# Normalised causal attention block with residual and low-rank feed-forward, 32 batches

A Trainium2 kernel in raw Bass, and a series of changes to it. Each change is traced through the code, then its result is given.

The kernel runs 32 batches as a software pipeline: `first` fills it, static steps 2 to 7 and 28 and a register loop over 8 to 27 run `step`, and `last` drains it. PE computes row-maximum scores, softmax scores, the product with V, projections and transposes into PSUM tensors such as `pv_bank`, `bank6`, `bank7` and the score banks. ACT applies `exp` and copies results out of PSUM, DVE does row maxima, division and residual sums, Pool masks and normalises, and SP moves rows. In each step PE finishes groups 2 and 3 of the preceding batch in `pv_bank` and starts groups 0 and 1 of the current one in `bank7`. Engines are ordered only by semaphores, whose counts mostly follow the batch number; static steps carry more waits than the loop, which relies on earlier waits of the same engine.

## The inputs

The reference program's inputs, by name, type and shape:

~~~text
L0_attn_x: float32 [32, 256, 128]
L0_attn_ln_w: float32 [128]
L0_attn_ln_b: float32 [128]
L0_attn_wq: float32 [16, 128, 8]
L0_attn_wk: float32 [16, 128, 8]
L0_attn_wv: float32 [16, 128, 8]
L0_attn_wo: float32 [128, 128]
L0_ffn_W: float32 [128, 128]
L0_ffn_b: float32 [128]
L0_ffn_lora_down: float32 [4, 100]
L0_ffn_lora_up: float32 [50, 4]
L0_ffn_down_aux: float32 [100, 128]
L0_ffn_up_aux: float32 [128, 50]
~~~

## The kernel

This version passes the check below. Parts that the changes do not touch are left out, as marked.

~~~python
from contextlib import ExitStack
import concourse.bass as bass
from concourse import mybir
F32 = mybir.dt.float32
BF16 = mybir.dt.bfloat16
ALU = mybir.AluOpType
ACT = mybir.ActivationFunctionType
AX = mybir.AxisListType
P = 128
BATCHES, SEQ, D = 32, 256, 128
HEADS = 16
HD = D // HEADS
NB = SEQ // P
PARTS = 3
PART_ROWS = PARTS * HD
SPLIT_ROWS = PARTS * PART_ROWS
MAX_PARTS = 2
SCORE_ROWS = SPLIT_ROWS + MAX_PARTS
GROUP = 4
GROUPS = HEADS // GROUP
HALF = HEADS // 2
HALVES = HEADS // HALF
VW = P // GROUP
SUB = VW // 2
VBLOCK = VW + SUB
PW = SEQ + P
EPS = 1e-5
SCALE = float(HD) ** -0.5
RING = 4
STEP_FROM, LOOP_FROM, LOOP_TO, STEP_TO = 2, 8, 28, 29
RANK, DDIM, UDIM = 4, 100, 50
NORMS = 3
Q_SCALE = 2.0 ** -72
RUN = 3
FIRST_XR = 2
Q_MASK = [2.0 ** 70, 2.0 ** -5, 2.0 ** -80]
K_MASK = [0.0, -(2.0 ** -94), -(2.0 ** -19)]
K_AFTER = -(2.0 ** 56)
UNITS = 12
SCORE_BANKS = 3
SCORE_BANK = [0, 1, 2] * 4 + [0, 1, 2, 1]
def last_in_bank(h):
    g = h - 1
    while SCORE_BANK[g % HEADS] != SCORE_BANK[h]:
        g -= 1
    return g
def head(slot):
    return slot // HALF * HALF + 2 * (slot % GROUP) + slot % HALF // GROUP
class Iteration:
    def __init__(self, eng, base, u, cache):
        self.eng, self.base, self.u, self.cache = eng, base, u, cache
        self.static = isinstance(base, int)
    def runs(self, offset):
        return not self.static or 0 <= self.base + self.u + offset < BATCHES
    def follows(self, offset):
        return self.runs(offset) and (not self.static or self.base + self.u + offset > 0)
    def batch(self, offset):
        return self.base + (self.u + offset)
    def ring(self, offset):
        return ((self.base if self.static else LOOP_FROM) + self.u + offset) % RING
    def done(self, offset, per=1, extra=0):
        c = self.u + offset + 1
        if self.static:
            return per * min(max(0, self.base + c), BATCHES + extra)
        if (c, per) not in self.cache:
            self.cache[c, per] = self.eng.snap((self.base + c) * per if per > 1 else self.base + c)
        return self.cache[c, per]
    def parity(self, offset):
        return ((self.base if self.static else LOOP_FROM) + self.u + offset) % 2
# ... lines 70 to 80 left out
def build(nc, x, ln_w, ln_b, wq, wk, wv, wo, w_t, bias, down_t, up_t, down_aux, up_aux_t, out):
    with ExitStack() as ctx:
        def sb(name, shape, dt=F32):
            return ctx.enter_context(nc.sbuf_tensor(name, shape, dt))
        def sem(name):
            return ctx.enter_context(nc.semaphore(name))
        def sems(name, n):
            return [sem(f"{name}{i}") for i in range(n)]
        def bank(name):
            return ctx.enter_context(nc.psum_tensor(name, [P, 512], F32))
# ... lines 91 to 139 left out
        q_rows = [nc.dram_tensor(f"q_rows{i}", [(PART_ROWS + MAX_PARTS) * HEADS, SEQ], BF16).ap() for i in range(2)]
        k_rows = [nc.dram_tensor(f"k_rows{i}", [(2 * PARTS - 1) * P, SEQ], BF16).ap() for i in range(2)]
# ... lines 142 to 178 left out
        N_CONST = 7
        N_MASKS = 4 + 2 * RUN
        EXPAND = 16 * 2 * PARTS
        STORES = 16 * 2
        MAX_ROWS = 16 * MAX_PARTS
        s_passed = {e: sem(f"waits_passed_{e}") for e in ("sp", "pool", "dve")}
        def alone(eng, name):
            eng.sem_inc(s_passed[name], 1)
        block = ctx.enter_context(nc.Block())
        def rows(dram, batch):
            return dram[bass.ds(batch, 1), :, :].rearrange("o (n p) d -> p (o n) d", p=P)
        Z_AT, F_AT = -6, -7
        def norms(it, o):
            return not it.static or 0 <= it.base + o < BATCHES - F_AT
        def turns(it, o):
            return it.done(o, 1, -F_AT)
        def columns(it, o):
            parts = [k for k, offset in enumerate((o, o + Z_AT, o + F_AT)) if it.runs(offset)]
            return slice(NB * parts[0], NB * parts[-1] + NB)
        def first_use(it, offset):
            return it.static and 0 <= it.base + offset < RING
        @block.sync
        def _(sp):
            def load_weights():
                for tile, dram in weights:
                    sp.dma_start(tile[:, :], dram[:, :]).then_inc(s_w, 16)
            def store_zero_rows():
                sp.wait_ge(s_zero, 1)
                for rows_of in q_rows:
                    sp.dma_start(rows_of[PARTS * P:, :], zero_rows[:, :]).then_inc(s_zero, 16)
            def load_xa(it, o):
                sp.wait_ge(s_xhat, it.done(o - RING))
                sp.wait_ge(s_xa, it.done(o - 1, 16))
                sp.dma_start(xa[it.ring(o)][:, :, :], rows(x, it.batch(o))).then_inc(s_xa, 16)
            def load_xr(it, o):
                used, landed = it.done(o - 2), it.done(o - 1, 16)
                sp.wait_ge(s_z, used)
                alone(sp, "sp")
                sp.wait_ge(s_xr, landed)
                sp.dma_start(xr[it.parity(o)][:, :, :], rows(x, it.batch(o))).then_inc(s_xr, 16)
# ... lines 219 to 230 left out
            def expand(it, o):
                if it.static:
                    sp.wait_ge(s_zero, 33)
                    if first_use(it, o):
                        sp.wait_ge(s_slot[it.base + o], 2)
                sp.wait_ge(s_score[HEADS - 1], it.done(o - RING))
                alone(sp, "sp")
                sp.wait_ge(s_expand[0], it.done(o - 1, EXPAND))
# ... lines 239 to 241 left out
                for half in range(HALVES):
# ... lines 243 to 247 left out
                    for turn in range(PARTS):
                        a, n = turn * PART_ROWS, PART_ROWS + (MAX_PARTS if turn == PARTS - 1 else 0)
                        sp.dma_start(qx[r][a:a + n, heads, :], q[0:n, heads, :]).then_inc(s_expand[half], 16)
                    if half == 0:
                        sp.wait_ge(s_stored, it.done(o, STORES))
                    for turn in range(PARTS):
                        a = turn * PART_ROWS
                        sp.dma_start(kx[r][a:a + PART_ROWS, heads, :],
                                     k[turn * HD:turn * HD + PART_ROWS, heads, :]).then_inc(s_expand[half], 16)
            def store_first_queries():
                sp.wait_ge(s_p3q, 1)
                sp.dma_start(q_rows[0][0:PARTS * P, :].rearrange("(i p) s -> p i s", p=P), parts[:, 0:PARTS, 0, :])\
                    .then_inc(s_q_stored, 16)
            def expand_first_queries(half):
                if half == 0:
                    sp.wait_ge(s_zero, 33)
# ... lines 264 to 267 left out
                for turn in range(PARTS):
                    a, n = turn * PART_ROWS, PART_ROWS + (MAX_PARTS if turn == PARTS - 1 else 0)
                    sp.dma_start(qx[0][a:a + n, heads, :], q[0:n, heads, :]).then_inc(s_expand[half], 16)
            def expand_first_keys_turn():
                sp.wait_ge(s_stored, STORES)
                a = (PARTS - 1) * PART_ROWS
                k = k_rows[0].rearrange("(r h) s -> r h s", h=HEADS)
                sp.dma_start(kx[0][a:a + PART_ROWS, 0:HALF, :], k[(PARTS - 1) * HD:(PARTS - 1) * HD + PART_ROWS, 0:HALF, :])\
                    .then_inc(s_expand[0], 16)
            def load_max_rows(it, o):
                sp.wait_ge(s_mT, it.done(o))
                for part in range(MAX_PARTS):
                    sp.dma_start(qx[it.ring(o)][SPLIT_ROWS + part:SPLIT_ROWS + part + 1, :, :],
                                 mT[part * HEADS:(part + 1) * HEADS, :]).then_inc(s_mrow, 16)
            def store_y(it, o):
                made, landed = it.done(o), it.done(o - 1, 16)
                sp.wait_ge(s_st, landed)
                alone(sp, "sp")
                sp.wait_ge(s_y, made)
                sp.dma_start(rows(out, it.batch(o)), y[it.parity(o)][:, :, :]).then_inc(s_st, 16)
# ... lines 288 to 306 left out
            def step(it):
                if it.runs(-4) and not (it.static and it.base - 4 < FIRST_XR):
                    load_xr(it, -4)
                if it.runs(0):
                    expand(it, 0)
                if it.follows(4):
                    load_xa(it, 4)
                if it.runs(-7):
                    store_y(it, -7)
                if it.runs(-1):
                    load_max_rows(it, -1)
                if it.runs(1):
                    store_parts(it, 1)
# ... lines 320 to 346 left out
            iterate(sp, first, step, last)
            sp.wait_ge(s_st, 16 * BATCHES)
        @block.gpsimd
        def _(pool):
# ... lines 351 to 377 left out
            def fill_v(slot):
                pool.memset(v_ext[slot][:, :, :, :], 0.0).then_inc(s_vfill, 1)
                pool.wait_ge(s_vfill, 2 * slot + 1)
                pool.memset(v_ext[slot][:, :, :, SUB + HD:SUB + HD + 1], 1.0).then_inc(s_vfill, 1)
            def rstd(it, o):
                p = it.parity(o)
# ... lines 384 to 395 left out
            def normalize(to, source, p, first, signal):
                for n in range(NB):
                    ins = pool.tensor_scalar(to[:, n, :], source[:, n, :], mv[p][:, first + n, 0:1],
                                             rs[p][:, first + n:first + n + 1], ALU.subtract, ALU.mult)
                ins.then_inc(signal, 1)
# ... lines 401 to 418 left out
            def third_parts(it, o):
                pool.wait_ge(s_p2, it.done(o))
                pool.tensor_tensor(parts[:, 2, :, :], rest[:, :, :], parts[:, 1, :, :], ALU.subtract).then_inc(s_p3, 1)
            def mask(it, o, group):
                pool.wait_ge(s_exp[GROUP * group + GROUP - 1], it.done(o))
                if not it.static:
                    alone(pool, "pool")
                t = probs[:, GROUP * group:GROUP * group + GROUP, :].rearrange("p h (c s) -> p (h c) s", s=SEQ)[:, :, 0:P]
                pool.affine_select(out=t, in_=t, compare_op=ALU.is_ge, fill=0.0, base=0,
                                   pattern=[[0, GROUP * NB], [1, P]], channel_multiplier=-1)\
                    .then_inc(s_mask[group], 1)
            def last_rstd(nth, o, of_f):
                k, turn = (2, o - F_AT) if of_f else (1, o - Z_AT)
# ... lines 432 to 437 left out
            def mask_last_heads(first, n):
                pool.wait_ge(s_exp[first + n - 1], BATCHES)
                t = probs[:, first:first + n, :].rearrange("p h (c s) -> p (h c) s", s=SEQ)[:, :, 0:P]
                pool.affine_select(out=t, in_=t, compare_op=ALU.is_ge, fill=0.0, base=0,
# ... lines 442 to 474 left out
            def step(it):
                if it.runs(-1):
                    mask(it, -1, 3)
                if it.runs(0):
                    mask(it, 0, 0)
                    mask(it, 0, 1)
                if it.runs(1):
                    split_maxima(it, 1)
                if it.runs(3):
                    third_parts(it, 3)
                if norms(it, 4):
                    rstd(it, 4)
                if it.runs(4):
                    normalize_x(it, 4)
                if it.runs(0):
                    mask(it, 0, 2)
# ... lines 491 to 509 left out
                mask_last_heads(HEADS - 1, 1)
                last_rstd(1, 29, True)
                last_rstd(2, 30, False)
                last_rstd(3, 30, True)
                last_rstd(4, 31, False)
                last_rstd(5, 31, True)
            iterate(pool, first, step, last)
        @block.scalar
        def _(act):
            def exp(it, o, h):
                act.wait_ge(s_score[h], it.done(o))
                if h % GROUP == 0 and (it.static or h in (8,)):
                    act.wait_ge(s_pv[h // GROUP], it.done(o - 1))
                act.activation(probs[:, h, 0:PW], score_bank[SCORE_BANK[h]][:, 0:PW], ACT.Exp, scale=SCALE / Q_SCALE)\
                    .then_inc(s_exp[h], 1)
            def copy_maxT(it, o):
                act.wait_ge(s_mTp, it.done(o))
                if it.static:
                    act.wait_ge(s_mrow, it.done(o - 1, MAX_ROWS))
                act.activation(mT[:, :], bank6[:, :].bitcast(BF16)[0:MAX_PARTS * HEADS, 0:SEQ], ACT.Copy)\
                    .then_inc(s_mT, 1)
            def copy_pv(it, o, half, bank=pv_bank):
                act.wait_ge(s_pv[2 * half + 1], it.done(o))
                if it.static:
                    act.wait_ge(s_ot[half], it.done(o - 1))
                act.activation(pv_s[half][:, :], bank[:, 0:SEQ], ACT.Copy).then_inc(s_pvs[half], 1)
            def first_parts(it, o):
                act.wait_ge(s_qk, it.done(o))
                act.wait_ge(s_q_stored, it.done(o - 1, 16))
                act.wait_ge(s_stored, it.done(o - 1, STORES))
                act.activation(parts[:, 0, :, :], bank6[:, :].rearrange("p (a s) -> p a s", a=2), ACT.Copy)\
                    .then_inc(s_p1, 1)
            def second_parts(it, o):
                act.wait_ge(s_rest, it.done(o))
                act.activation(parts[:, 1, :, :], rest[:, :, :], ACT.Copy).then_inc(s_p2, 1)
            def first_parts_half(which):
                act.wait_ge((s_q0, s_qk)[which], 1)
                act.activation(parts[:, 0, which, :], (score_bank[0], bank6)[which][:, 0:SEQ], ACT.Copy)\
                    .then_inc((s_p1q, s_p1)[which], 1)
            def second_parts_half(which):
                act.wait_ge((s_restq, s_rest)[which], 1)
                act.activation(parts[:, 1, which, :], rest[:, which, :], ACT.Copy).then_inc((s_p2q, s_p2)[which], 1)
            def store_first_keys():
                act.wait_ge(s_p3, 1)
                for first, n in ((0, PARTS), (PARTS, PARTS - 1)):
                    act.dma_start(k_rows[0][first * P:(first + n) * P, :].rearrange("(i p) s -> p i s", p=P),
                                  parts[:, 0:n, 1, :]).then_inc(s_stored, 16)
            def expand_first_keys(half):
                if half == 0:
                    act.wait_ge(s_slot[0], 2)
# ... lines 560 to 562 left out
                for turn in range(PARTS - (half == 0)):
                    a = turn * PART_ROWS
                    act.dma_start(kx[0][a:a + PART_ROWS, heads, :], k[turn * HD:turn * HD + PART_ROWS, heads, :])\
                        .then_inc(s_expand[half], 16)
            def fill_queries(slot):
                act.wait_ge(s_mask_made, N_MASKS)
                act.activation(qx[slot][64:P, :, :].rearrange("p h (n s) -> p (h n) s", s=P),
                               mask_q[64:P, :].rearrange("p (o s) -> p o s", o=1).to_broadcast([64, HEADS * NB, P]),
                               ACT.Copy).then_inc(s_slot[slot], 1)
            def fill_keys(slot):
                act.wait_ge(s_mask_made, N_MASKS)
                act.activation(kx[slot][64:P, :, :].rearrange("p h (n s) -> p (h n) s", s=P),
                               mask_k[64:P, :].rearrange("p (o s) -> p o s", o=1).to_broadcast([64, HEADS * NB, P]),
                               ACT.Copy).then_inc(s_slot[slot], 1)
            def copy_v(it, o):
                act.wait_ge(s_v, it.done(o))
                if it.static:
                    act.wait_ge(s_vfill, 2 * min(RING, it.base + o + 1))
                    act.wait_ge(s_pv[GROUPS - 1], it.done(o - RING))
                act.activation(v_ext[it.ring(o)][:, :, :, SUB:SUB + HD],
                               bank7[:, 0:SEQ].rearrange("p (n h e) -> p n h e", n=NB, h=HEADS), ACT.Copy)\
                    .then_inc(s_vx, 1)
            def scale_yT(it, o):
                act.wait_ge(s_xT, it.done(o))
# ... lines 587 to 591 left out
            def copy_attnT(it, o):
                act.wait_ge(s_aT, it.done(o))
                if it.static:
                    act.wait_ge(s_wo, it.done(o - 1))
                act.activation(attnT[:, :], bank7[:, 0:SEQ], ACT.Copy).then_inc(s_aTs, 1)
            def copy_zT(it, o):
                act.wait_ge(s_zT, it.done(o))
                if it.static:
                    act.wait_ge(s_ff, it.done(o - 1))
                act.activation(zT[:, :], bank6[:, 0:SEQ], ACT.Copy).then_inc(s_zTs, 1)
            def normalize_f(it, o, *made):
                act.wait_ge(*(made or (s_rs, turns(it, o - F_AT))))
                act.wait_ge(s_st, it.done(o - 2, 16))
                r = rs[it.parity(o - F_AT)]
# ... lines 606 to 609 left out
            def first(at):
# ... lines 611 to 666 left out
                exp(at, 1, 10)
                copy_v(at, 4)
                copy_maxT(at, 2)
                exp(at, 1, 11)
                exp(at, 1, 12)
                exp(at, 1, 13)
                scale_yT(at, 5)
                exp(at, 1, 14)
                copy_pv(at, 1, 0)
                exp(at, 1, 15)
                exp(at, 2, 0)
                copy_attnT(at, 0)
                exp(at, 2, 1)
                exp(at, 2, 2)
                exp(at, 2, 3)
                copy_zT(at, 0)
                exp(at, 2, 4)
                exp(at, 2, 5)
                exp(at, 2, 6)
                exp(at, 2, 7)
                first_parts(at, 5)
                exp(at, 2, 8)
                second_parts(at, 5)
                copy_pv(at, 1, 1)
                copy_maxT(at, 3)
                exp(at, 2, 9)
                exp(at, 2, 10)
            def step(it):
                if it.runs(0):
                    copy_pv(it, 0, 0, bank7)
                    exp(it, 0, 11)
                if it.runs(3):
                    copy_v(it, 3)
                if it.runs(0):
                    exp(it, 0, 12)
                    exp(it, 0, 13)
                    exp(it, 0, 14)
                    exp(it, 0, 15)
                if it.runs(1):
                    exp(it, 1, 0)
                if it.runs(-1):
                    copy_attnT(it, -1)
                if it.runs(1):
                    exp(it, 1, 1)
                    exp(it, 1, 2)
                    exp(it, 1, 3)
                if it.runs(4):
                    scale_yT(it, 4)
                if it.runs(1):
                    exp(it, 1, 4)
                    exp(it, 1, 5)
                if it.runs(-1):
                    copy_zT(it, -1)
                if it.runs(1):
                    exp(it, 1, 6)
                    exp(it, 1, 7)
                if it.runs(4):
                    first_parts(it, 4)
                if it.runs(1):
                    exp(it, 1, 8)
                if it.runs(4):
                    second_parts(it, 4)
                if it.runs(0):
                    copy_pv(it, 0, 1)
                if it.runs(2):
                    copy_maxT(it, 2)
                if it.runs(1):
                    exp(it, 1, 9)
                if it.runs(-3):
                    normalize_f(it, -3)
                if it.runs(1):
                    exp(it, 1, 10)
            def last(at):
                exp(at, 29, 11)
                copy_attnT(at, 28)
                exp(at, 29, 12)
                exp(at, 29, 13)
                exp(at, 29, 14)
                exp(at, 30, 0)
                exp(at, 29, 15)
                exp(at, 30, 1)
                exp(at, 30, 2)
                exp(at, 30, 3)
                copy_pv(at, 29, 0)
                exp(at, 30, 4)
                exp(at, 30, 5)
# ... lines 753 to 800 left out
        def _(dve):
# ... lines 802 to 808 left out
            def low_rank(stage):
                dve.wait_ge(s_low, stage + 1)
                if stage == 0:
                    dve.tensor_copy(bias_t[:, :], pv_bank[:, 0:D])
                    dve.tensor_copy(low1[:, :], pv_bank[0:RANK, D:2 * D]).then_inc(s_lowc, 1)
                elif stage == 1:
                    dve.tensor_copy(low2[:, :], pv_bank[0:UDIM, 0:D]).then_inc(s_lowc, 1)
                elif stage == 2:
                    dve.wait_ge(s_w, N_W)
                    dve.tensor_tensor(wd_s[:, :], pv_bank[:, 0:D], w_raw[:, :], ALU.add).then_inc(s_lowc, 1)
                    dve.wait_ge(s_const, N_CONST)
                    dve.wait_ge(s_lowc, 3)
                    dve.tensor_tensor(wi_s[:, :], wd_s[:, :], ident[:, :], ALU.add).then_inc(s_lowc, 1)
                elif stage == 3:
                    dve.tensor_copy(bias_s[:, :], pv_bank[:, D:2 * D])
                    dve.tensor_copy(wc_s[:, :], pv_bank[:, 0:D]).then_inc(s_lowc, 1)
                else:
                    dve.tensor_copy(wf_s[:, :], pv_bank[:, 0:D]).then_inc(s_lowc, 1)
            def scale_wq():
                dve.wait_ge(s_w1, N_W1)
                dve.tensor_scalar(wq_t[:, :], wq_s[:, :], Q_SCALE, None, ALU.mult).then_inc(s_wqt, 1)
            def fill_queries(slot):
                dve.wait_ge(s_mask_made, N_MASKS)
                dve.tensor_copy(qx[slot][64:P, :, :].rearrange("p h (n s) -> p (h n) s", s=P),
                                mask_q[64:P, :].rearrange("p (o s) -> p o s", o=1).to_broadcast([64, HEADS * NB, P]))\
                    .then_inc(s_slot[slot], 1)
            def fill_keys(slot):
                dve.wait_ge(s_mask_made, N_MASKS)
                dve.tensor_copy(kx[slot][64:P, :, :].rearrange("p h (n s) -> p (h n) s", s=P),
                                mask_k[64:P, :].rearrange("p (o s) -> p o s", o=1).to_broadcast([64, HEADS * NB, P]))\
                    .then_inc(s_slot[slot], 1)
# ... lines 840 to 847 left out
            def copy_attnT(it, o):
                dve.wait_ge(s_aT, it.done(o))
                dve.wait_ge(s_wo, it.done(o - 1))
                dve.tensor_copy(attnT[:, :], bank7[:, 0:SEQ]).then_inc(s_aTs, 1)
            def copy_zT(it, o):
                dve.wait_ge(s_zT, it.done(o))
                dve.wait_ge(s_ff, it.done(o - 1))
                dve.tensor_copy(zT[:, :], bank6[:, 0:SEQ]).then_inc(s_zTs, 1)
            def normalize_f(it, o, *made):
                dve.wait_ge(*(made or (s_rs, turns(it, o - F_AT))))
                dve.wait_ge(s_y, it.done(o - 1))
                dve.wait_ge(s_st, it.done(o - 2, 16))
# ... lines 860 to 887 left out
            def last_norm(nth, o, of_f):
# ... lines 889 to 891 left out
                dve.wait_ge(ready, o + 1)
                dve.wait_ge(s_mv, BATCHES - F_AT - 3)
                if nth > 1:
                    dve.wait_ge(s_lmv, nth - 1)
                for n in range(NB):
                    ins = dve.bn_stats(st[:, k * NB + n, :], source[:, n, :])
                ins.then_inc(s_lstat, 1)
                dve.wait_ge(s_rs, BATCHES - F_AT - 3)
                dve.wait_ge(s_f, BATCHES - 2)
                dve.wait_ge(s_y, turn - 2 + F_AT + 1)
                dve.wait_ge(s_lstat, nth)
# ... lines 903 to 917 left out
            def second_rest(it, o):
# ... lines 919 to 921 left out
                dve.tensor_tensor(rest[:, :, :], bank6[:, :].rearrange("p (a s) -> p a s", a=2),
                                  parts[:, 0, :, :], ALU.subtract).then_inc(s_rest, 1)
            def pvT(bank):
                return bank[:, 0:SEQ].rearrange("p (n c w) -> p n c w", n=NB, c=HALF)
            def reciprocals(it, o, half, bank=bank7):
                dve.wait_ge(s_ot[half], it.done(o))
                dve.reciprocal(rden[half][:, :, :], pvT(bank)[:, :, :, HD]).then_inc(s_rden[half], 1)
            def divide(it, o, half, bank=bank7):
                dve.wait_ge(s_rden[half], it.done(o))
                if it.static:
                    dve.wait_ge(s_aT, it.done(o - 1))
                if not it.static:
                    alone(dve, "dve")
                dve.tensor_tensor(attn[:, :, half * HALF * HD:(half + 1) * HALF * HD].rearrange("p n (c e) -> p n c e", c=HALF),
                                  pvT(bank)[:, :, :, 0:HD],
                                  rden[half][:, :, :].rearrange("p n (c o) -> p n c o", o=1).to_broadcast([P, NB, HALF, HD]),
                                  ALU.mult).then_inc(s_norm[half], 1)
            def rest_half(which):
                dve.wait_ge((s_p1q, s_p1)[which], 1)
                dve.tensor_tensor(rest[:, which, :], (score_bank[0], bank6)[which][:, 0:SEQ], parts[:, 0, which, :], ALU.subtract)\
                    .then_inc((s_restq, s_rest)[which], 1)
            def third_parts_half(which):
                dve.wait_ge((s_p2q, s_p2)[which], 1)
                dve.tensor_tensor(parts[:, 2, which, :], rest[:, which, :], parts[:, 1, which, :], ALU.subtract)\
                    .then_inc((s_p3q, s_p3)[which], 1)
            def residual(it, o):
# ... lines 948 to 951 left out
                dve.scalar_tensor_tensor(out=z[:, :, :], in0=xr[it.parity(o)][:, :, :], scalar=2.0,
                                         in1=bank7[:, 0:SEQ].rearrange("p (n d) -> p n d", n=NB),
                                         op0=ALU.mult, op1=ALU.add).then_inc(s_z, 1)
            def scale_ff(it, o, bank=bank7, made=()):
                dve.wait_ge(s_ff, it.done(o))
                dve.wait_ge(*(made or (s_rs, turns(it, o - Z_AT))))
                if it.static:
                    dve.wait_ge(s_y, it.done(o - 2))
# ... lines 960 to 1058 left out
            def step(it):
                if norms(it, 4):
                    norm_stats(it, 4)
                    norm_aggregate(it, 4)
                if it.runs(-1):
                    reciprocals(it, -1, 1)
                if it.runs(2):
                    row_max(it, 2, 0)
                    row_max(it, 2, 1)
                if it.runs(-1):
                    divide(it, -1, 1)
                if it.runs(2):
                    row_max(it, 2, 2)
                    row_max(it, 2, 3)
                if it.runs(-2):
                    scale_ff(it, -2)
                if it.runs(2):
                    row_max(it, 2, 4)
                    row_max(it, 2, 5)
                    row_max(it, 2, 6)
                if it.runs(-1):
                    residual(it, -1)
                if it.runs(2):
                    row_max(it, 2, 7)
                    row_max(it, 2, 8)
                if it.runs(0):
                    reciprocals(it, 0, 0)
                if it.runs(2):
                    row_max(it, 2, 9)
                    row_max(it, 2, 10)
                if it.runs(0):
                    divide(it, 0, 0)
                if it.runs(2):
                    row_max(it, 2, 11)
                if it.runs(4):
                    second_rest(it, 4)
# ... lines 1095 to 1146 left out
        def _(pe):
# ... lines 1148 to 1167 left out
            def bank_free(it, *users):
                for signal, offset in users:
                    if it.runs(offset):
                        pe.wait_ge(signal, it.done(offset))
                        return
            def max_scores(it, o, unit):
                q, k = qx[it.ring(o)], kx[it.ring(o)]
                quad, kind = unit // 3, unit % 3
                if unit % (UNITS // HALVES) == 0:
                    pe.wait_ge(s_expand[unit // (UNITS // HALVES)], it.done(o, EXPAND))
                pe.wait_ge(s_mread[(unit - 2) % UNITS], it.done(o if unit >= 2 else o - 1))
                b = max_bank[unit % 2]
                if kind == 0:
                    for g in range(GROUP):
                        h = quad * GROUP + g
                        ins = pe.matmul(b[:, g * P:g * P + P], q[:, h, 0:P], k[:, h, 0:P], start=True, stop=True)
                else:
                    for g in range(2):
                        h = quad * GROUP + 2 * (kind - 1) + g
                        pe.matmul(b[:, g * SEQ:g * SEQ + P], q[:, h, P:SEQ], k[:, h, P:SEQ], start=True, stop=True)
                        ins = pe.matmul(b[:, g * SEQ + P:g * SEQ + SEQ], q[0:SCORE_ROWS, h, P:SEQ],
                                        k[0:SCORE_ROWS, h, 0:P], start=True, stop=True)
                ins.then_inc(s_mscore[unit], 1)
            def scores(it, o, h):
                q, k, i = qx[it.ring(o)], kx[it.ring(o)], head(h)
                if h == 0:
                    pe.wait_ge(s_mrow, it.done(o, MAX_ROWS))
                last = last_in_bank(h)
                if it.static or h > 0:
                    pe.wait_ge(s_exp[last % HEADS], it.done(o if last >= 0 else o - 1))
                b = score_bank[SCORE_BANK[h]]
                pe.matmul(b[:, 0:SEQ], k[0:SCORE_ROWS, i, 0:P], q[0:SCORE_ROWS, i, :], start=True, stop=True)
                pe.matmul(b[:, SEQ:PW], k[0:SCORE_ROWS, i, P:SEQ], q[0:SCORE_ROWS, i, P:SEQ],
                          start=True, stop=True).then_inc(s_score[h], 1)
            def pv(it, o, group, bank=pv_bank):
                r, sub = it.ring(o), group % 2
                pe.wait_ge(s_mask[group], it.done(o))
                if it.static:
                    if it.base + o == 0:
                        pe.wait_ge(s_lowc, 6)
                if group == 0:
                    pe.wait_ge(s_vx, it.done(o))
                if sub == 0 and bank is pv_bank:
                    if it.static:
                        pe.wait_ge(s_pvs[0], it.done(o - 1 + group // 2))
                    pe.wait_ge(s_pvs[1], it.done(o - 1))
                window = slice(0, VW) if sub else slice(SUB, SUB + VW)
                for n in range(NB):
                    for g in range(GROUP):
                        h = GROUP * group + g
                        ins = pe.matmul(bank[VW * g:VW * g + VW, n * P:SEQ], v_ext[r][:, n, head(h), window],
                                        probs[:, h, 0:SEQ] if n == 0 else probs[:, h, SEQ:PW],
                                        start=(n == 0 and sub == 0), stop=(n == NB - 1 and sub == 1),
                                        skip_group_check=True)
                ins.then_inc(s_pv[group], 1)
            def transpose2(to, source, signal):
                for n in range(NB):
                    ins = pe.transpose(to[:, n * P:n * P + P], source(n), ident[:, :])
                ins.then_inc(signal, 1)
            def linear(to, source, weight, signal):
                for n in range(NB):
                    ins = pe.matmul(to[:, n * D:n * D + D], source[:, n * P:n * P + P], weight[:, :],
                                    start=True, stop=True)
                ins.then_inc(signal, 1)
            def pv_last_heads(first, n):
                pe.wait_ge(s_mask[GROUPS - 1], BATCHES + (first + n == HEADS))
                window = slice(0, VW)
                for b in range(NB):
                    for h in range(first, first + n):
                        g = h % GROUP
                        ins = pe.matmul(pv_bank[VW * g:VW * g + VW, b * P:SEQ], v_ext[(BATCHES - 1) % RING][:, b, head(h), window],
                                        probs[:, h, 0:SEQ] if b == 0 else probs[:, h, SEQ:PW],
                                        start=False, stop=b == NB - 1, skip_group_check=True)
                if first + n == HEADS:
                    ins.then_inc(s_pv[GROUPS - 1], 1)
            def pv_transpose(it, o, half, bank=bank7):
                pe.wait_ge(s_pvs[half], it.done(o))
                transpose2(bank, lambda n: pv_s[half][:, n * P:n * P + P], s_ot[half])
            def attn_transpose(it, o):
                if it.static:
                    pe.wait_ge(s_norm[0], it.done(o))
                if it.static:
                    pe.wait_ge(s_norm[1], it.done(o))
                transpose2(bank7, lambda n: attn[:, n, :], s_aT)
            def project(it, o):
                pe.wait_ge(s_aTs, it.done(o))
                linear(bank7, attnT, wo_s, s_wo)
            def z_transpose(it, o):
                if it.static:
                    pe.wait_ge(s_z, it.done(o))
                transpose2(bank6, lambda n: z[:, n, :], s_zT)
            def feed_forward(it, o, bank=bank7):
                if it.static:
                    pe.wait_ge(s_zTs, it.done(o))
                linear(bank, zT, wf_s, s_ff)
            def keep_busy(n):
                for _ in range(n):
                    pe.matmul(score_bank[1][:, :], ident_b[:, :],
                              ident_b[:, :].rearrange("p (o s) -> p o s", o=1).to_broadcast([P, GROUP, P]),
                              start=True, stop=True)
            def x_transpose(it, o):
                pe.wait_ge(s_xhat, it.done(o))
                transpose2(bank6, lambda n: xhat[:, n, :], s_xT)
# ... lines 1271 to 1277 left out
            def first_queries():
                pe.wait_ge(s_wqt, 1)
                pe.wait_ge(s_yT, 1)
                pe.matmul(score_bank[0][:, 0:SEQ], wq_t[:, :], yT[:, :], start=True, stop=True).then_inc(s_q0, 1)
            def first_keys():
                pe.wait_ge(s_yT, 1)
                pe.matmul(bank6[:, 0:SEQ], wk_s[:, :], yT[:, :], start=True, stop=True).then_inc(s_qk, 1)
            def values(it, o):
                if it.static:
                    pe.wait_ge(s_w, N_W)
                    pe.wait_ge(s_yT, it.done(o))
                linear(bank7, yT, wv_s, s_v)
            def max_transpose(it, o):
                pe.wait_ge(s_mp2, it.done(o))
                for n in range(NB):
                    ins = pe.transpose(bank6[:, :].bitcast(BF16)[:, n * P:n * P + P], mpart[:, n, :], ident_b[:, :])
                ins.then_inc(s_mTp, 1)
            def first(at):
# ... lines 1296 to 1308 left out
                queries_keys(at, 1)
                pe.wait_ge(s_vx, at.done(0))
                values(at, 1)
                keep_busy(14)
# ... lines 1313 to 1325 left out
                max_scores(at, 0, 5)
                pe.wait_ge(s_vx, at.done(1))
                values(at, 2)
                max_scores(at, 0, 6)
# ... lines 1330 to 1371 left out
                scores(at, 0, 10)
                pe.wait_ge(s_vx, at.done(2))
                values(at, 3)
                scores(at, 0, 11)
# ... lines 1376 to 1390 left out
                max_scores(at, 2, 5)
                pe.wait_ge(s_vx, at.done(3))
                pv_transpose(at, 0, 0)
                max_scores(at, 2, 6)
# ... lines 1395 to 1423 left out
                scores(at, 1, 13)
                pe.wait_ge(s_vx, at.done(4))
                pv_transpose(at, 0, 1)
                max_scores(at, 3, 2)
# ... lines 1428 to 1440 left out
                max_scores(at, 3, 7)
                scores(at, 2, 2)
                scores(at, 2, 3)
                pe.wait_ge(s_aTs, at.done(0))
                project(at, 0)
                max_scores(at, 3, 8)
                scores(at, 2, 4)
                max_scores(at, 3, 9)
                pe.wait_ge(s_yT, at.done(5))
                z_transpose(at, 0)
                pe.wait_ge(s_z, at.done(0))
                pv_transpose(at, 1, 0)
                scores(at, 2, 5)
                scores(at, 2, 6)
                max_scores(at, 3, 10)
                pe.wait_ge(s_zTs, at.done(0))
                queries_keys(at, 5)
                scores(at, 2, 7)
                max_scores(at, 3, 11)
                scores(at, 2, 8)
            def step(it):
                if it.runs(0):
                    scores(it, 0, 9)
                if it.runs(-1):
                    pv(it, -1, 2)
                    pv(it, -1, 3)
                if it.runs(0):
                    if it.static:
                        bank_free(it, (s_norm[0], -1), (s_z, -2), (s_aTs, -2), (s_f, -3), (s_norm[1], -2), (s_vx, 2))
                    else:
                        pe.wait_ge(s_norm[0], it.done(-1))
                    pv(it, 0, 0, bank7)
                    pv(it, 0, 1, bank7)
                if it.runs(0):
                    scores(it, 0, 10)
                if it.runs(1):
                    if it.static:
                        bank_free(it, (s_rest, 3), (s_zTs, -2), (s_yT, 3), (s_mT, 0))
                    else:
                        pe.wait_ge(s_rest, it.done(3))
                    max_transpose(it, 1)
                if it.runs(0):
                    scores(it, 0, 11)
                if it.runs(3):
                    pe.wait_ge(s_pvs[0], it.done(0))
                    values(it, 3)
                if it.runs(2):
                    max_scores(it, 2, 0)
                    max_scores(it, 2, 1)
                if it.runs(-1):
                    if it.static:
                        bank_free(it, (s_vx, 3), (s_norm[0], -1), (s_z, -2), (s_aTs, -2), (s_f, -3), (s_norm[1], -2))
                    else:
                        pe.wait_ge(s_vx, it.done(3))
                    pv_transpose(it, -1, 1)
                if it.runs(2):
                    max_scores(it, 2, 2)
                if it.runs(0):
                    scores(it, 0, 12)
                    scores(it, 0, 13)
                if it.runs(2):
                    max_scores(it, 2, 3)
                if it.runs(-2):
                    if it.static:
                        bank_free(it, (s_norm[1], -1), (s_vx, 3), (s_norm[0], -1), (s_z, -2), (s_aTs, -2), (s_f, -3))
                    else:
                        pe.wait_ge(s_norm[1], it.done(-1))
                    feed_forward(it, -2)
                if it.runs(0):
                    scores(it, 0, 14)
                if it.runs(2):
                    max_scores(it, 2, 4)
                if it.runs(0):
                    scores(it, 0, 15)
                if it.runs(1):
                    scores(it, 1, 0)
                if it.runs(2):
# ... lines 1518 to 1575 left out
            def last(at):
# ... lines 1577 to 1664 left out
                scores(at, 31, 12)
                pe.wait_ge(s_mread[11], BATCHES)
                feed_forward(at, 29, max_bank[1])
                scores(at, 31, 13)
# ... lines 1669 to 1674 left out
                pv(at, 31, 2)
                pe.wait_ge(s_mread[10], BATCHES)
                pv_transpose(at, 31, 0, max_bank[0])
                pv_last_heads(HEADS - GROUP, GROUP - 1)
                pv_last_heads(HEADS - 1, 1)
                pe.wait_ge(s_zTs, at.done(29))
                z_transpose(at, 30)
                pe.wait_ge(s_exp[12], BATCHES)
                pv_transpose(at, 31, 1, score_bank[0])
                pe.wait_ge(s_f, at.done(29))
# ... lines 1685 to 1697 left out
def kernel(**inputs):
# ... lines 1699 to 1701 left out
    def of(name):
        return np.asarray(inputs[name])
    def heads_inner(w):
        return w.transpose(1, 2, 0).reshape(D, D)
# ... lines 1706 to 1722 left out
    args = [nc.dram_tensor(k, a.shape, mybir.dt.from_np(a.dtype), kind="ExternalInput").ap() for k, a in arrays.items()]
    out = nc.dram_tensor("out", (BATCHES, SEQ, D), F32, kind="ExternalOutput").ap()
# ... lines 1725 to 1728 left out
~~~

## The check

Each version is built for the chip and then run in the instruction-level simulator with its race detector on. The run must end, and the outputs must be finite and agree with the reference within bounds. A version can fail by a data race (a PSUM bank conflict among them), a semaphore race, a deadlock, NaN or inf, wrong values, a read of memory that it has not written, or a refusal by the build. The simulator fills memory that was never written with NaN and refuses most reads of bytes that still belong to an earlier tile.

## Change 1, to the kernel above

~~~diff
--- before.py
+++ after.py
@@ -1205,12 +1205,10 @@
                 if it.static:
                     if it.base + o == 0:
                         pe.wait_ge(s_lowc, 6)
-                if group == 0:
-                    pe.wait_ge(s_vx, it.done(o))
-                if sub == 0 and bank is pv_bank:
-                    if it.static:
-                        pe.wait_ge(s_pvs[0], it.done(o - 1 + group // 2))
-                    pe.wait_ge(s_pvs[1], it.done(o - 1))
+                    if group == 0:
+                        pe.wait_ge(s_vx, it.done(o))
+                    if sub == 0:
+                        pe.wait_ge(s_pvs[1 - group // 2], it.done(o - 1 + group // 2))
                 window = slice(0, VW) if sub else slice(SUB, SUB + VW)
                 for n in range(NB):
                     for g in range(GROUP):
~~~

In pv, the change puts the wait on s_vx under it.static and replaces the waits on s_pvs[0] and s_pvs[1] with one static wait on s_pvs[1 - group // 2]. Two things are to be checked: whether earlier PE waits order the loop's pv matmuls after the copy_v and copy_pv they depend on, and whether pv(it, 0, 0, bank7) in static steps can always have its s_pvs[1] count reached.

In loop step b, `pv(it, 0, 0, bank7)` reads the slot that copy_v filled for batch b. Three steps earlier PE waited for s_vx at b+1, through `pe.wait_ge(s_vx, it.done(3))` or the static bank_free list headed by `(s_vx, 3)`. `pv(it, -1, 2)` overwrites pv_bank, last read by copy_pv for half 1 of batch b-2. In step b-1 `pv_transpose(it, -1, 1)` waited for s_pvs[1] at b-1, which is that copy. Earlier waits order both. In static steps group 2's wait for s_pvs[0] at b covers that copy too, since ACT runs it before half 0 of batch b-1.

In a static step, group 0 asks for s_pvs[1] at b: half 1 of batch b-1. That copy needs s_pv[3] at b, raised by `pv(it, -1, 3)` just above, and s_ot[1] at b-1, raised before this step.

In front of it ACT holds exp of head 8 for batch b and second_parts for b+3. PE itself awaits s_exp[8] in `scores(it, 0, 11)` and s_rest at b+4 before `max_transpose(it, 1)`. The PE calls up to there, pv for groups 0 and 1, `scores(it, 0, 10)` and max_transpose, feed ACT's step b, exp of head 10 and copy_maxT, all behind the copy on ACT. No circle of waits closes.

Verdict: it passes the check.

Result: the version passed the check.

## Change 2, to the kernel above

~~~diff
--- before.py
+++ after.py
@@ -1207,9 +1207,8 @@
                         pe.wait_ge(s_lowc, 6)
                 if group == 0:
                     pe.wait_ge(s_vx, it.done(o))
-                if sub == 0 and bank is pv_bank:
-                    if it.static:
-                        pe.wait_ge(s_pvs[0], it.done(o - 1 + group // 2))
+                if sub == 0:
+                    pe.wait_ge(s_pvs[0], it.done(o - 1 + group // 2))
                     pe.wait_ge(s_pvs[1], it.done(o - 1))
                 window = slice(0, VW) if sub else slice(SUB, SUB + VW)
                 for n in range(NB):
~~~

In pv, the change drops the bank and it.static conditions, so that every call with sub == 0 waits on both s_pvs[0] and s_pvs[1]. Two things are to be checked: whether ACT can finish copy_pv for half 1 of the preceding batch while PE waits before pv(it, 0, 0, bank7), and whether the loop's group 2 wait on s_pvs[0] names a count already within ACT's reach.

In step b, `pv(it, 0, 0, bank7)` now asks for s_pvs[1] at b, raised by copy_pv for half 1 of batch b-1. That copy waits for s_pv[3] at b, which `pv(it, -1, 3)` directly above raises, and in static steps for s_ot[1] at b-1, raised before this step. Ahead of it ACT holds exp of head 8 for batch b, whose s_pv[2] count b comes from `pv(it, -1, 2)`, and second_parts, which needs s_rest at b+4. PE awaits s_exp[8] itself in `scores(it, 0, 11)`, and s_rest at b+4 before `max_transpose(it, 1)`. The PE calls on the way, pv for groups 0 and 1, `scores(it, 0, 10)` and max_transpose, serve ACT's step b, exp of head 10 and copy_maxT, all later on ACT than the copy. ACT therefore finishes it while PE waits.

The loop's group 2 call has o = -1, so `it.done(o - 1 + group // 2)` is b: half 0 of batch b-1. In step b-1 PE already passed `pe.wait_ge(s_pvs[0], it.done(0))` before `values(it, 3)`, the same count b. Group 0's s_pvs[0] count is also b. The s_pvs[1] count b-1 was passed in `pv_transpose(it, -1, 1)` of step b-1. These waits cannot block.

Verdict: it passes the check.

Result: the version passed the check.

## Change 3, on top of change 2

~~~diff
--- before.py
+++ after.py
@@ -528,11 +528,11 @@
                     act.wait_ge(s_mrow, it.done(o - 1, MAX_ROWS))
                 act.activation(mT[:, :], bank6[:, :].bitcast(BF16)[0:MAX_PARTS * HEADS, 0:SEQ], ACT.Copy)\
                     .then_inc(s_mT, 1)
-            def copy_pv(it, o, half, bank=pv_bank):
+            def copy_pv(it, o, half):
                 act.wait_ge(s_pv[2 * half + 1], it.done(o))
                 if it.static:
                     act.wait_ge(s_ot[half], it.done(o - 1))
-                act.activation(pv_s[half][:, :], bank[:, 0:SEQ], ACT.Copy).then_inc(s_pvs[half], 1)
+                act.activation(pv_s[half][:, :], pv_bank[:, half * SEQ:half * SEQ + SEQ], ACT.Copy).then_inc(s_pvs[half], 1)
             def first_parts(it, o):
                 act.wait_ge(s_qk, it.done(o))
                 act.wait_ge(s_q_stored, it.done(o - 1, 16))
@@ -687,19 +687,17 @@
                 first_parts(at, 5)
                 exp(at, 2, 8)
                 second_parts(at, 5)
+                copy_v(at, 5)
                 copy_pv(at, 1, 1)
                 copy_maxT(at, 3)
                 exp(at, 2, 9)
                 exp(at, 2, 10)
             def step(it):
                 if it.runs(0):
-                    copy_pv(it, 0, 0, bank7)
                     exp(it, 0, 11)
-                if it.runs(3):
-                    copy_v(it, 3)
-                if it.runs(0):
                     exp(it, 0, 12)
                     exp(it, 0, 13)
+                    copy_pv(it, 0, 0)
                     exp(it, 0, 14)
                     exp(it, 0, 15)
                 if it.runs(1):
@@ -728,6 +726,8 @@
                     second_parts(it, 4)
                 if it.runs(0):
                     copy_pv(it, 0, 1)
+                if it.runs(4):
+                    copy_v(it, 4)
                 if it.runs(2):
                     copy_maxT(it, 2)
                 if it.runs(1):
@@ -1199,8 +1199,8 @@
                 pe.matmul(b[:, 0:SEQ], k[0:SCORE_ROWS, i, 0:P], q[0:SCORE_ROWS, i, :], start=True, stop=True)
                 pe.matmul(b[:, SEQ:PW], k[0:SCORE_ROWS, i, P:SEQ], q[0:SCORE_ROWS, i, P:SEQ],
                           start=True, stop=True).then_inc(s_score[h], 1)
-            def pv(it, o, group, bank=pv_bank):
-                r, sub = it.ring(o), group % 2
+            def pv(it, o, group):
+                r, half, sub = it.ring(o), group // 2, group % 2
                 pe.wait_ge(s_mask[group], it.done(o))
                 if it.static:
                     if it.base + o == 0:
@@ -1208,13 +1208,12 @@
                 if group == 0:
                     pe.wait_ge(s_vx, it.done(o))
                 if sub == 0:
-                    pe.wait_ge(s_pvs[0], it.done(o - 1 + group // 2))
-                    pe.wait_ge(s_pvs[1], it.done(o - 1))
+                    pe.wait_ge(s_pvs[half], it.done(o - 1))
                 window = slice(0, VW) if sub else slice(SUB, SUB + VW)
                 for n in range(NB):
                     for g in range(GROUP):
                         h = GROUP * group + g
-                        ins = pe.matmul(bank[VW * g:VW * g + VW, n * P:SEQ], v_ext[r][:, n, head(h), window],
+                        ins = pe.matmul(pv_bank[VW * g:VW * g + VW, half * SEQ + n * P:half * SEQ + SEQ], v_ext[r][:, n, head(h), window],
                                         probs[:, h, 0:SEQ] if n == 0 else probs[:, h, SEQ:PW],
                                         start=(n == 0 and sub == 0), stop=(n == NB - 1 and sub == 1),
                                         skip_group_check=True)
@@ -1234,7 +1233,7 @@
                 for b in range(NB):
                     for h in range(first, first + n):
                         g = h % GROUP
-                        ins = pe.matmul(pv_bank[VW * g:VW * g + VW, b * P:SEQ], v_ext[(BATCHES - 1) % RING][:, b, head(h), window],
+                        ins = pe.matmul(pv_bank[VW * g:VW * g + VW, SEQ + b * P:2 * SEQ], v_ext[(BATCHES - 1) % RING][:, b, head(h), window],
                                         probs[:, h, 0:SEQ] if b == 0 else probs[:, h, SEQ:PW],
                                         start=False, stop=b == NB - 1, skip_group_check=True)
                 if first + n == HEADS:
@@ -1464,12 +1463,14 @@
                     pv(it, -1, 2)
                     pv(it, -1, 3)
                 if it.runs(0):
+                    pv(it, 0, 0)
+                    pv(it, 0, 1)
+                if it.runs(3):
                     if it.static:
                         bank_free(it, (s_norm[0], -1), (s_z, -2), (s_aTs, -2), (s_f, -3), (s_norm[1], -2), (s_vx, 2))
                     else:
                         pe.wait_ge(s_norm[0], it.done(-1))
-                    pv(it, 0, 0, bank7)
-                    pv(it, 0, 1, bank7)
+                    values(it, 3)
                 if it.runs(0):
                     scores(it, 0, 10)
                 if it.runs(1):
@@ -1480,9 +1481,6 @@
                     max_transpose(it, 1)
                 if it.runs(0):
                     scores(it, 0, 11)
-                if it.runs(3):
-                    pe.wait_ge(s_pvs[0], it.done(0))
-                    values(it, 3)
                 if it.runs(2):
                     max_scores(it, 2, 0)
                     max_scores(it, 2, 1)
~~~

The change gives each half of pv its own columns of pv_bank, waits only on s_pvs[half], and moves values and copy_v. Two things are to be checked: whether PE writes and start flags in one half of pv_bank leave the other half safe for copy_pv, and whether the moved values and copy_v keep bank7 and s_vx ordered without a cycle of waits.

`bank` allocates `[P, 512]` F32, which is 2 KiB per partition: pv_bank is one PSUM bank, and its halves are columns 0 to 255 and 256 to 511 of it. A start flag clears written-bits over the whole bank in the quadrants its matmul writes, but the other half's groups are complete by then and its data stays, so the flags do no harm.

The accesses do. Of the two s_pvs counts, group 0 of batch b waits only for s_pvs[0] at b. In step, `pv(it, 0, 0)` follows `pv(it, -1, 3)` directly, and copy_pv for half 1 of batch b-1 starts once that raises s_pv[3]; no wait between them names s_pvs[1]. In first, batch 1's group 0 likewise waits for s_pvs[0] at 1 while ACT may still be reading half 1 of batch 0. The Trainium skill's PSUM page says an ACT read and a PE write on one bank and quadrant collide even at disjoint columns. This is a data race that a chip would suffer too.

The moved calls close no circle: copy_v for batch b+3 needs `values(it, 3)`, which follows `pv(it, -1, 3)`, and bank7's next user waits for s_vx.

Verdict: it fails with a data race.

Result: the version failed with a data race.

~~~text
PsumBankConflict: PSUM bank conflict (core 0): PE WRITE(pv_bank) and the earlier Activation READ(pv_bank) both use PSUM bank 5, partitions 0-31, and nothing orders them: the earlier instruction is Activation instruction #63 and engine PE is only synchronized with Activation instructions through #62. Two engines may not access one 2048-byte PSUM bank within the same 32-partition quadrant at the same time, reads included and whether or not their bytes overlap (here partitions 0-127 on Activation and 0-31 on PE): the bank is one single-ported RAM per partition and the hardware does not arbitrate. On trn2 the NEFF runs to completion and NRT reports TRAINIUM_NC_ERROR_TYPE_PSUM_COLLISION (NRT_EXEC_COMPLETED_WITH_ERR, code 1004), a colliding read can return corrupted data and a colliding Activation or DVE write is mostly dropped; measured for every pairing of a PE write, an Activation read or write and a DVE read or write in one block, clean across quadrants and across banks. Order the two with a semaphore wait, or put them on different banks. (neuron-cc's scheduler fences such pairs, in a pass concourse does not run; Tile serializes the accesses to each PSUM bank.)
[cut]
~~~

## Change 4, on top of change 1

~~~diff
--- before.py
+++ after.py
@@ -532,7 +532,7 @@
                 act.wait_ge(s_pv[2 * half + 1], it.done(o))
                 if it.static:
                     act.wait_ge(s_ot[half], it.done(o - 1))
-                act.activation(pv_s[half][:, :], bank[:, 0:SEQ], ACT.Copy).then_inc(s_pvs[half], 1)
+                act.activation(pv_s[half][:, :], pv_bank[:, 0:SEQ], ACT.Copy).then_inc(s_pvs[half], 1)
             def first_parts(it, o):
                 act.wait_ge(s_qk, it.done(o))
                 act.wait_ge(s_q_stored, it.done(o - 1, 16))
@@ -687,19 +687,17 @@
                 first_parts(at, 5)
                 exp(at, 2, 8)
                 second_parts(at, 5)
+                copy_v(at, 5)
                 copy_pv(at, 1, 1)
                 copy_maxT(at, 3)
                 exp(at, 2, 9)
                 exp(at, 2, 10)
             def step(it):
                 if it.runs(0):
-                    copy_pv(it, 0, 0, bank7)
                     exp(it, 0, 11)
-                if it.runs(3):
-                    copy_v(it, 3)
-                if it.runs(0):
                     exp(it, 0, 12)
                     exp(it, 0, 13)
+                    copy_pv(it, 0, 0)
                     exp(it, 0, 14)
                     exp(it, 0, 15)
                 if it.runs(1):
@@ -728,6 +726,8 @@
                     second_parts(it, 4)
                 if it.runs(0):
                     copy_pv(it, 0, 1)
+                if it.runs(4):
+                    copy_v(it, 4)
                 if it.runs(2):
                     copy_maxT(it, 2)
                 if it.runs(1):
@@ -1199,7 +1199,7 @@
                 pe.matmul(b[:, 0:SEQ], k[0:SCORE_ROWS, i, 0:P], q[0:SCORE_ROWS, i, :], start=True, stop=True)
                 pe.matmul(b[:, SEQ:PW], k[0:SCORE_ROWS, i, P:SEQ], q[0:SCORE_ROWS, i, P:SEQ],
                           start=True, stop=True).then_inc(s_score[h], 1)
-            def pv(it, o, group, bank=pv_bank):
+            def pv(it, o, group):
                 r, sub = it.ring(o), group % 2
                 pe.wait_ge(s_mask[group], it.done(o))
                 if it.static:
@@ -1213,7 +1213,7 @@
                 for n in range(NB):
                     for g in range(GROUP):
                         h = GROUP * group + g
-                        ins = pe.matmul(bank[VW * g:VW * g + VW, n * P:SEQ], v_ext[r][:, n, head(h), window],
+                        ins = pe.matmul(pv_bank[VW * g:VW * g + VW, n * P:SEQ], v_ext[r][:, n, head(h), window],
                                         probs[:, h, 0:SEQ] if n == 0 else probs[:, h, SEQ:PW],
                                         start=(n == 0 and sub == 0), stop=(n == NB - 1 and sub == 1),
                                         skip_group_check=True)
@@ -1239,7 +1239,8 @@
                 if first + n == HEADS:
                     ins.then_inc(s_pv[GROUPS - 1], 1)
             def pv_transpose(it, o, half, bank=bank7):
-                pe.wait_ge(s_pvs[half], it.done(o))
+                if it.static or half in ():
+                    pe.wait_ge(s_pvs[half], it.done(o))
                 transpose2(bank, lambda n: pv_s[half][:, n * P:n * P + P], s_ot[half])
             def attn_transpose(it, o):
                 if it.static:
@@ -1457,19 +1458,17 @@
                 max_scores(at, 3, 11)
                 scores(at, 2, 8)
             def step(it):
-                if it.runs(0):
-                    scores(it, 0, 9)
                 if it.runs(-1):
                     pv(it, -1, 2)
                     pv(it, -1, 3)
-                if it.runs(0):
+                if it.runs(3):
                     if it.static:
                         bank_free(it, (s_norm[0], -1), (s_z, -2), (s_aTs, -2), (s_f, -3), (s_norm[1], -2), (s_vx, 2))
                     else:
                         pe.wait_ge(s_norm[0], it.done(-1))
-                    pv(it, 0, 0, bank7)
-                    pv(it, 0, 1, bank7)
+                    values(it, 3)
                 if it.runs(0):
+                    scores(it, 0, 9)
                     scores(it, 0, 10)
                 if it.runs(1):
                     if it.static:
@@ -1479,9 +1478,6 @@
                     max_transpose(it, 1)
                 if it.runs(0):
                     scores(it, 0, 11)
-                if it.runs(3):
-                    pe.wait_ge(s_pvs[0], it.done(0))
-                    values(it, 3)
                 if it.runs(2):
                     max_scores(it, 2, 0)
                     max_scores(it, 2, 1)
@@ -1491,6 +1487,9 @@
                     else:
                         pe.wait_ge(s_vx, it.done(3))
                     pv_transpose(it, -1, 1)
+                if it.runs(0):
+                    pv(it, 0, 0)
+                    pv(it, 0, 1)
                 if it.runs(2):
                     max_scores(it, 2, 2)
                 if it.runs(0):
~~~

The change computes and copies both pv halves through pv_bank, moves pv, values, scores, copy_pv and copy_v, and makes the s_pvs wait in pv_transpose static only. Two things are to be checked: whether in the loop every pv overwrites pv_bank only after copy_pv has read the previous half, and whether every loop pv_transpose reads pv_s[half] only after copy_pv has written it.

Groups 2 and 3 of batch b-1 open loop step b, and they overwrite half 0 of batch b-1. `scores(it, 0, 9)` waits for s_exp[6] of batch b with no scores call before it in the step, so head 6 was scored in step b-1. Head 6 shares its score bank with head 3, so that call waited for s_exp[3] at b+1. On ACT, whose queue the Trainium skill's PSUM page calls strict FIFO, `exp(it, 1, 3)` stands behind `copy_pv(it, 0, 0)`: half 0 was already copied. Before groups 0 and 1 of batch b, `pe.wait_ge(s_vx, it.done(3))` asks for b+4. That is `copy_v(it, 4)` of ACT's step b-1, directly behind `copy_pv(it, 0, 1)`, so half 1 of b-1 was copied.

The same s_vx wait precedes `pv_transpose(it, -1, 1)`, which covers pv_s[1]. For pv_s[0], the bank_free list gives bank7's users from the latest back: `(s_norm[0], -1)`, then `(s_z, -2)`. Half 0's transpose of batch b thus follows project of b-1. project waits for s_aTs at b, from `copy_attnT(it, -1)`, which ACT runs after `copy_pv(it, 0, 0)`. Both reads are ordered. The moved `copy_v(it, 4)` refills batch b's slot, but `copy_pv(it, 0, 1)` in front of it has waited for s_pv[3] at b+1.

Verdict: it passes the check.

Result: the version passed the check.

## Change 5, on top of change 4

~~~diff
--- before.py
+++ after.py
@@ -528,7 +528,7 @@
                     act.wait_ge(s_mrow, it.done(o - 1, MAX_ROWS))
                 act.activation(mT[:, :], bank6[:, :].bitcast(BF16)[0:MAX_PARTS * HEADS, 0:SEQ], ACT.Copy)\
                     .then_inc(s_mT, 1)
-            def copy_pv(it, o, half, bank=pv_bank):
+            def copy_pv(it, o, half):
                 act.wait_ge(s_pv[2 * half + 1], it.done(o))
                 if it.static:
                     act.wait_ge(s_ot[half], it.done(o - 1))
@@ -1205,10 +1205,11 @@
                 if it.static:
                     if it.base + o == 0:
                         pe.wait_ge(s_lowc, 6)
-                    if group == 0:
-                        pe.wait_ge(s_vx, it.done(o))
-                    if sub == 0:
-                        pe.wait_ge(s_pvs[1 - group // 2], it.done(o - 1 + group // 2))
+                if group == 0:
+                    pe.wait_ge(s_vx, it.done(o))
+                if sub == 0:
+                    pe.wait_ge(s_pvs[0], it.done(o - 1 + group // 2))
+                    pe.wait_ge(s_pvs[1], it.done(o - 1))
                 window = slice(0, VW) if sub else slice(SUB, SUB + VW)
                 for n in range(NB):
                     for g in range(GROUP):
~~~

The change removes the bank parameter of copy_pv and makes pv wait on s_vx, s_pvs[0] and s_pvs[1] in both static and loop steps. Two things are to be checked: whether ACT can reach each s_vx and s_pvs count that pv awaits without itself waiting on later PE work, and whether the loop's pv_transpose reads pv_s[half] only after copy_pv has written it.

In step b, group 2 of batch b-1 asks for s_pvs[0] at b and s_pvs[1] at b-1. Static steps already had the first wait. In the loop, PE scored head 6 of batch b in step b-1, waiting for `exp(it, 1, 3)`, which ACT runs after `copy_pv(it, 0, 0)`. The second count was covered in step b-1 by the s_vx wait, or the static s_pvs[1] wait, at `pv_transpose(it, -1, 1)`.

Group 0 of batch b asks for s_vx at b+1 and both s_pvs at b. In the loop PE has just passed `pe.wait_ge(s_vx, it.done(3))`, count b+4, and ACT's `copy_v(it, 4)` stands behind `copy_pv(it, 0, 1)` of b-1. In static steps bank_free and pv_transpose make the matching waits. These copies need `pv(it, -1, 3)` and `values(it, 3)`, both earlier on PE, so no circle closes.

pv_transpose of half 1 stands behind that s_vx wait, hence behind its copy. The bank_free order, `(s_norm[0], -1)` then `(s_z, -2)`, puts half 0's transpose after project, whose s_aTs wait covers `copy_attnT(it, -1)`, issued on ACT after `copy_pv(it, 0, 0)`. Both pv_s reads are ordered.

Verdict: it passes the check.

Result: the version passed the check.
